# A change to a kernel

A Trainium2 kernel in Tile. Each change is traced through the code before it is run; then its result is given, and at the end why.

## The inputs

From the reference program:

~~~python
kernel_name = 'mk_prb_d1_jaxref_r8_6bbae1'
~~~

The reference program's inputs, by name, type and shape:

~~~text
L0_attn_x: float32 [32, 256, 128]
L0_attn_Wq: float32 [128, 128]
L0_attn_Wk: float32 [128, 128]
L0_attn_Wv: float32 [128, 128]
L0_attn_Wo: float32 [128, 128]
L0_ffn_ln1_w: float32 [128]
L0_ffn_ln1_b: float32 [128]
L0_ffn_in_proj_w: float32 [384, 128]
L0_ffn_in_proj_b: float32 [384]
L0_ffn_out_proj_w: float32 [128, 128]
L0_ffn_out_proj_b: float32 [128]
L0_ffn_ln2_w: float32 [128]
L0_ffn_ln2_b: float32 [128]
L0_ffn_router_w: float32 [8, 128]
L0_ffn_w1: float32 [8, 128, 256]
L0_ffn_w2: float32 [8, 256, 128]
~~~

## The kernel

This version passes the check below.

~~~python
import math
from contextlib import ExitStack
import numpy as np
import concourse.bass as bass
import concourse.tile as tile
from concourse import mybir
from concourse._compat import with_exitstack
F32 = mybir.dt.float32
AF = mybir.ActivationFunctionType
ALU = mybir.AluOpType
AX = mybir.AxisListType
PSUM = bass.MemoryType.PSUM
P = 128
NB = 32
SEQ = 256
NH, HD = 16, 8
NE, FF = 8, 256
NCHUNK = 16
EPS = 1e-5
NEG = -1.0e30
C_ID = 0
C_PAD = C_ID + P
C_VAR = C_PAD + 2 * P
C_ONE9 = C_VAR + P
C_HALF = C_ONE9 + 1
C_M4 = C_HALF + 2
C_MV = C_M4 + 4
C_CAUSAL = C_MV + P
C_IOTA = C_CAUSAL + 32
C_ALL = C_IOTA + NE
def constants():
    c = np.zeros((P, C_ALL), np.float32)
    c[:, C_ID:C_ID + P] = np.eye(P)
    for n in range(NH):
        g, m = n // 2 % 2, n // 4 * 2 + n % 2
        for d in range(HD):
            c[8 * n:8 * n + 8, C_PAD + g * P + 16 * m + d] -= 1.0 / HD
            c[8 * n + d, C_PAD + g * P + 16 * m + d] += 1.0
    for m in range(8):
        c[16 * m:16 * m + 8, C_VAR + 16 * m + 8] = 1.0 / (HD - 1)
        c[16 * m + 9, C_ONE9] = 1.0
    p = np.arange(P)
    c[p, C_HALF + (p // 16) % 2] = 1.0
    c[p, C_M4 + (p // 8) % 4] = 1.0
    c[:, C_MV:C_MV + P] = (p[:, None] // 32) == ((p[None, :] // 8) % 4)
    c[:, C_CAUSAL:C_CAUSAL + 32] = np.where(np.arange(32)[None, :] <= (p % 32)[:, None], 0.0, NEG)
    c[:, C_IOTA:C_IOTA + NE] = np.arange(NE) - NE
    return c
@with_exitstack
def block_kernel(
    ctx: ExitStack,
    tc: tile.TileContext,
    x: bass.AP,
    Wq: bass.AP,
    Wk: bass.AP,
    Wv: bass.AP,
    Wo: bass.AP,
    ln1_w: bass.AP,
    ln1_b: bass.AP,
    in_proj_w: bass.AP,
    in_proj_b: bass.AP,
    out_proj_w: bass.AP,
    out_proj_b: bass.AP,
    ln2_w: bass.AP,
    ln2_b: bass.AP,
    router_w: bass.AP,
    w1: bass.AP,
    w2: bass.AP,
    consts: bass.AP,
    out: bass.AP,
):
    nc = tc.nc
    ctx.enter_context(nc.allow_non_contiguous_dma(reason="vectors over partitions"))
    xv = x.rearrange("s (i c k) e -> i c s k e", c=4, k=4)
    ov = out.rearrange("s (i c k) e -> i c s k e", c=4, k=4)
    cp = ctx.enter_context(tc.tile_pool(name="cp", bufs=1))
    cst = cp.tile([P, C_ALL], F32, name="cst")
    nc.sync.dma_start(cst, consts)
    ident = cst[:, C_ID:C_ID + P]
    cpad = cst[:, C_PAD:C_PAD + 2 * P]
    cvar = cst[:, C_VAR:C_VAR + P]
    one9 = cst[:, C_ONE9:C_ONE9 + 1]
    half = cst[:, C_HALF:C_HALF + 2]
    maskv = cst[:, C_MV:C_MV + P]
    causal = cst[:, C_CAUSAL:C_CAUSAL + 32]
    iota = cst[:, C_IOTA:C_IOTA + NE]
    xnT = cp.tile([P, NCHUNK, 512], F32, name="xnT")
    hnT2 = cp.tile([P, NCHUNK, 512], F32, name="hnT2")
    accT = cp.tile([P, NCHUNK, 512], F32, name="accT")
    gates = cp.tile([P, NCHUNK, 4, NE], F32, name="gates")
    vec = cp.tile([P, 7], F32, name="vec")
    for n, v in enumerate((ln1_w, ln1_b, ln2_w, ln2_b)):
        nc.gpsimd.dma_start(vec[:, n:n + 1], v.rearrange("(p o) -> p o", o=1))
    nc.gpsimd.dma_start(vec[:, 4:7], in_proj_b.rearrange("(t p) -> p t", p=P))
    l1w, l1b, l2w, l2b = (vec[:, n:n + 1] for n in range(4))
    bq, bk, bv = (vec[:, n:n + 1] for n in range(4, 7))
    bout = cp.tile([P, P], F32, name="bout")
    nc.gpsimd.dma_start(bout, out_proj_b.partition_broadcast(P))
    bk4 = cp.tile([P, 4], F32, name="bk4")
    nc.vector.tensor_scalar(bk4, cst[:, C_M4:C_M4 + 4], bk, None, ALU.mult)
    one9s = cp.tile([P, 2], F32, name="one9s")
    nc.vector.tensor_scalar(one9s, half, one9, None, ALU.mult)
    mhalf = cp.tile([P, 4, 1], F32, name="mhalf")
    nc.vector.memset(mhalf, -0.5)
    w1s = cp.tile([P, NE, FF], F32, name="w1s")
    w2s = cp.tile([P, NE, 2, P], F32, name="w2s")
    wv = cp.tile([P, P], F32, name="wv")
    wo = cp.tile([P, P], F32, name="wo")
    inT = cp.tile([P, 3, P], F32, name="inT")
    outT = cp.tile([P, P], F32, name="outT")
    rT = cp.tile([P, NE], F32, name="rT")
    wqk = cp.tile([P, 2, 2, P], F32, name="wqk")
    with tc.tile_pool(name="ld", bufs=1) as ld, tc.tile_pool(name="pld", bufs=2, space=PSUM) as pld:
        ipw = ld.tile([P, 3, P], F32, name="ipw")
        nc.scalar.dma_start(ipw, in_proj_w.rearrange("(t p) e -> p t e", p=P))
        opw = ld.tile([P, P], F32, name="opw")
        nc.scalar.dma_start(opw, out_proj_w)
        rw = ld.tile([NE, P], F32, name="rw")
        nc.scalar.dma_start(rw, router_w)
        qkw = ld.tile([P, 2, P], F32, name="qkw")
        nc.scalar.dma_start(qkw[:, 0, :], Wq)
        nc.scalar.dma_start(qkw[:, 1, :], Wk)
        nc.scalar.dma_start(wv, Wv)
        nc.scalar.dma_start(wo, Wo)
        pt = pld.tile([P, 4, P], F32, tag="pt", name="pt0")
        for n in range(3):
            nc.tensor.transpose(pt[:, n, :], ipw[:, n, :], ident)
        nc.tensor.transpose(pt[:, 3, :], opw, ident)
        nc.vector.tensor_copy(inT, pt[:, 0:3, :])
        nc.vector.tensor_copy(outT, pt[:, 3, :])
        pt = pld.tile([P, 4, P], F32, tag="pt", name="pt1")
        nc.tensor.transpose(pt[:, 0, :], qkw[:, 0, :], ident)
        nc.tensor.transpose(pt[:, 1, :], qkw[:, 1, :], ident)
        nc.tensor.transpose(pt[:, 2, 0:NE], rw, ident[0:NE, 0:NE])
        qkT = ld.tile([P, 2, P], F32, name="qkT")
        nc.vector.tensor_copy(qkT, pt[:, 0:2, :])
        nc.vector.tensor_copy(rT, pt[:, 2, 0:NE])
        for n in range(2):
            pw = pld.tile([P, 2 * P], F32, tag="pt", name=f"pw{n}")
            nc.tensor.matmul(pw, qkT[:, n, :], cpad, start=True, stop=True)
            nc.vector.tensor_copy(wqk[:, n].rearrange("p g m -> p (g m)"), pw)
    def norm_stats(pool, src, tag, i):
        st = pool.tile([P, 4, 6], F32, tag="st", name=f"st{tag}{i}")
        mv = pool.tile([P, 4, 2], F32, tag="mv", name=f"mv{tag}{i}")
        for k in range(4):
            nc.vector.bn_stats(st[:, k, :], src[:, k, :])
            nc.vector.bn_aggr(mv[:, k, :], st[:, k, :])
        rs = pool.tile([P, 4, 1], F32, tag="rs", name=f"rs{tag}{i}")
        nc.gpsimd.tensor_scalar(rs, mv[:, :, 1:2], EPS, None, ALU.add)
        nc.gpsimd.tensor_tensor(rs, rs, mhalf, ALU.pow)
        return mv, rs
    def normalise(dst, src, mv, rs):
        for k in range(4):
            nc.vector.tensor_scalar(
                dst[:, k, :], src[:, k, :], mv[:, k, 0:1], rs[:, k, :], ALU.subtract, ALU.mult
            )
    with tc.tile_pool(name="a2", bufs=2) as a2, tc.tile_pool(
        name="pm", bufs=4, space=PSUM
    ) as pm, tc.tile_pool(name="psc", bufs=2, space=PSUM) as psc:
        def transposed(src, tag, i):
            pt = pm.tile([P, 4, P], F32, tag="pm", name=f"pt{tag}{i}")
            for k in range(4):
                nc.tensor.transpose(pt[:, k, :], src[:, k, :], ident)
            return pt.rearrange("p k t -> p (k t)")
        def load(i):
            xt = a2.tile([P, 4, P], F32, tag="xt", name=f"xt{i}", bufs=3)
            for c in range(4):
                nc.sync.dma_start(xt[32 * c:32 * c + 32], xv[i, c])
            return xt
        def front(i, xt):
            mv, rs = norm_stats(a2, xt, "a", i)
            xn = a2.tile([P, 4, P], F32, tag="xn", name=f"xn{i}")
            normalise(xn, xt, mv, rs)
            nc.scalar.copy(xnT[:, i, :], transposed(xn, "a", i))
            mv, rs = norm_stats(a2, xn, "b", i)
            zn = a2.tile([P, 4, P], F32, tag="zn", name=f"zn{i}", bufs=1)
            normalise(zn, xn, mv, rs)
            hT = a2.tile([P, 512], F32, tag="hT", name=f"hT{i}", bufs=1)
            nc.scalar.activation(hT, transposed(zn, "b", i), AF.Identity, bias=l1b, scale=l1w)
            nc.gpsimd.tensor_tensor(xn, xn, bout.unsqueeze(1).to_broadcast([P, 4, P]), ALU.add)
            pq = pm.tile([P, 512], F32, tag="pm", name=f"pq{i}")
            nc.tensor.matmul(pq, inT[:, 0, :], hT, start=True, stop=True)
            qT = a2.tile([P, 512], F32, tag="qT", name=f"qT{i}")
            nc.scalar.activation(qT, pq, AF.Identity, bias=bq, scale=1.0)
            pk = pm.tile([P, 512], F32, tag="pm", name=f"pk{i}")
            nc.tensor.matmul(pk, inT[:, 1, :], hT, start=True, stop=True)
            kb = a2.tile([P, 4, 512], F32, tag="kb", name=f"kb{i}")
            for j in range(4):
                m = cst[:, C_M4 + j:C_M4 + j + 1]
                if j % 2:
                    nc.scalar.activation(kb[:, j, :], pk, AF.Identity, bias=bk4[:, j:j + 1], scale=m)
                else:
                    nc.vector.tensor_scalar(kb[:, j, :], pk, bk, m, ALU.add, ALU.mult)
            vb = a2.tile([P, 4, 4, P], F32, tag="vb", name=f"vb{i}")
            for k in range(4):
                pv = pm.tile([P, 4, P], F32, tag="pm", name=f"pv{i}_{k}")
                hr = a2.tile([P, 4, 4, 32], F32, tag="hr", name=f"hr{i}_{k}")
                nc.scalar.copy(
                    hr,
                    hT[:, k * P:(k + 1) * P]
                    .rearrange("p (c t) -> p c t", t=32)
                    .unsqueeze(2)
                    .to_broadcast([P, 4, 4, 32]),
                )
                for c in range(4):
                    nc.tensor.matmul(
                        pv[:, c, :],
                        hr[:, c].rearrange("p j t -> p (j t)"),
                        inT[:, 2, :],
                        start=True,
                        stop=True,
                    )
                nc.vector.tensor_tensor(
                    vb[:, k], pv, maskv.unsqueeze(1).to_broadcast([P, 4, P]), ALU.mult
                )
            return xn, qT, kb, vb
        def attention(i, qT, kb, vb):
            po = pm.tile([P, 4, P], F32, tag="pm", name=f"po{i}")
            for gp in range(2):
                sc = psc.tile([P, 2, 4, P], F32, tag="sc", name=f"sc{i}_{gp}")
                for k in range(4):
                    for gi in range(2):
                        r = 32 * (2 * gp + gi)
                        for c in range(4):
                            o = k * P + 32 * c
                            nc.tensor.matmul(
                                sc[32 * c:32 * c + 32, gi, k, :],
                                qT[r:r + 32, o:o + 32],
                                kb[r:r + 32, :, o:o + 32],
                                start=True,
                                stop=True,
                            )
                s1 = a2.tile([P, 32, 32], F32, tag="s1", name=f"s1{i}_{gp}")
                nc.vector.tensor_tensor(
                    s1,
                    sc.rearrange("p g k (j t) -> p (g k j) t", t=32),
                    causal.unsqueeze(1).to_broadcast([P, 32, 32]),
                    ALU.add,
                )
                mx = a2.tile([P, 32, 1], F32, tag="mx", name=f"mx{i}_{gp}")
                nc.vector.tensor_reduce(mx, s1, AX.X, ALU.max)
                nc.vector.tensor_tensor(s1, s1, mx.to_broadcast([P, 32, 32]), ALU.subtract)
                pr = a2.tile([P, 32, 32], F32, tag="pr", name=f"pr{i}_{gp}")
                nc.scalar.activation(pr, s1, AF.Exp, scale=1.0 / math.sqrt(HD))
                sm = a2.tile([P, 32, 1], F32, tag="sm", name=f"sm{i}_{gp}")
                nc.vector.tensor_reduce(sm, pr, AX.X, ALU.add)
                nc.vector.reciprocal(sm, sm)
                nc.vector.tensor_tensor(pr, pr, sm.to_broadcast([P, 32, 32]), ALU.mult)
                prf = pr.rearrange("p (g k j) t -> p g k (j t)", g=2, k=4)
                for gi in range(2):
                    g = 2 * gp + gi
                    pT = a2.tile([P, 512], F32, tag="pT", name=f"pT{i}_{g}")
                    nc.scalar.copy(pT, transposed(prf[:, gi], f"p{g}_", i))
                    for k in range(4):
                        for c in range(4):
                            o = k * P + 32 * c
                            nc.tensor.matmul(
                                po[32 * g:32 * g + 32, k, 32 * c:32 * c + 32],
                                vb[:, k, c, 32 * g:32 * g + 32],
                                pT[:, o:o + 32],
                                start=True,
                                stop=True,
                            )
            oT = a2.tile([P, 4, P], F32, tag="oT", name=f"oT{i}", bufs=1)
            nc.vector.tensor_scalar(oT, po, bv, None, ALU.add)
            return oT
        def first_max(src, tag, i):
            m = a2.tile([P, 4, 1], F32, tag="m", name=f"m{tag}{i}")
            t = a2.tile([P, 4, NE], F32, tag="t", name=f"t{tag}{i}")
            oh = a2.tile([P, 4, NE], F32, tag=f"oh{tag}", name=f"oh{tag}{i}")
            io = iota.unsqueeze(1).to_broadcast([P, 4, NE])
            nc.vector.tensor_reduce(m, src, AX.X, ALU.max)
            nc.vector.tensor_tensor(t, src, m.to_broadcast([P, 4, NE]), ALU.is_equal)
            nc.vector.tensor_tensor(t, t, io, ALU.mult)
            nc.vector.tensor_reduce(m, t, AX.X, ALU.min)
            nc.vector.tensor_tensor(oh, io, m.to_broadcast([P, 4, NE]), ALU.is_equal)
            return oh
        def back(i, xt, xn, oT):
            px = pm.tile([P, 4, P], F32, tag="pm", name=f"px{i}")
            for k in range(4):
                nc.tensor.matmul(px[:, k, :], oT[:, k, :], outT, start=True, stop=True)
            x1 = a2.tile([P, 4, P], F32, tag="x1", name=f"x1{i}")
            nc.vector.tensor_tensor(x1, px, xn, ALU.add)
            nc.gpsimd.tensor_tensor(xt, xt, x1, ALU.add)
            mv, rs = norm_stats(a2, x1, "c", i)
            normalise(x1, x1, mv, rs)
            nc.scalar.activation(hnT2[:, i, :], transposed(x1, "c", i), AF.Identity, bias=l2b, scale=l2w)
            nc.scalar.copy(accT[:, i, :], transposed(xt, "d", i))
            pl = pm.tile([P, 4, NE], F32, tag="pm", name=f"pl{i}")
            for k in range(4):
                nc.tensor.matmul(pl[:, k, :], hnT2[:, i, k * P:(k + 1) * P], rT, start=True, stop=True)
            m = a2.tile([P, 4, 1], F32, tag="m", name=f"ml{i}")
            rp = a2.tile([P, 4, NE], F32, tag="rp", name=f"rp{i}")
            nc.vector.tensor_reduce(m, pl, AX.X, ALU.max)
            nc.vector.tensor_tensor(rp, pl, m.to_broadcast([P, 4, NE]), ALU.subtract)
            nc.scalar.activation(rp, rp, AF.Exp)
            sm = a2.tile([P, 4, 1], F32, tag="sl", name=f"sl{i}")
            nc.vector.tensor_reduce(sm, rp, AX.X, ALU.add)
            nc.vector.reciprocal(sm, sm)
            nc.vector.tensor_tensor(rp, rp, sm.to_broadcast([P, 4, NE]), ALU.mult)
            oh1 = first_max(rp, "f", i)
            rest = a2.tile([P, 4, NE], F32, tag="rest", name=f"rest{i}")
            nc.vector.scalar_tensor_tensor(rest, oh1, -2.0, rp, ALU.mult, ALU.add)
            oh2 = first_max(rest, "s", i)
            nc.vector.tensor_tensor(oh1, oh1, oh2, ALU.add)
            nc.vector.tensor_tensor(gates[:, i], rp, oh1, ALU.mult)
        xts = {0: load(0), 1: load(1)}
        made = {0: front(0, xts[0])}
        for e in range(NE):
            nc.gpsimd.dma_start(w1s[:, e, :], w1[e])
            nc.gpsimd.dma_start(w2s[:, e], w2[e].rearrange("(f p) h -> p f h", p=P))
        for i in range(NCHUNK):
            if i + 1 < NCHUNK:
                made[i + 1] = front(i + 1, xts[i + 1])
            xn, qT, kb, vb = made.pop(i)
            oT = attention(i, qT, kb, vb)
            back(i, xts.pop(i), xn, oT)
            if i + 2 < NCHUNK:
                xts[i + 2] = load(i + 2)
    xs_all = xnT.rearrange("p i (k c s) -> p (i k c) s", k=4, c=4)
    acc_all = accT.rearrange("p i (k c s) -> p (i k c) s", k=4, c=4)
    with tc.tile_pool(name="b1", bufs=1) as b1, tc.tile_pool(name="b2", bufs=2) as b2, tc.tile_pool(
        name="psc", bufs=3, space=PSUM
    ) as psc, tc.tile_pool(name="pav", bufs=1, space=PSUM) as pav, tc.tile_pool(
        name="pb", bufs=1, space=PSUM
    ) as pb:
        NV = 3
        vaugs = []
        for n in range(NV):
            va = b1.tile([P, 2, NH, 32], F32, tag=f"va{n}", name=f"va{n}")
            nc.gpsimd.memset(va, 0.0)
            for h in range(2):
                nc.gpsimd.memset(
                    va.rearrange("p i (m h) d -> p (i m) h d", h=2)[:, :, h, 16 + h:17 + h], 1.0
                )
            vaugs.append(va)
        mts = []
        for n in range(2):
            mt = b1.tile([P, 2, P], F32, tag=f"mt{n}", name=f"mt{n}")
            nc.gpsimd.memset(mt, 0.0)
            mts.append(mt)
        NU = 2 * NB
        xs, ot, qas, kas, pps, sqs, exs, pos, oas = {}, {}, {}, {}, {}, {}, {}, {}, {}
        def gather(s):
            xs[s] = b2.tile([P, SEQ], F32, tag="xs", name=f"xs{s}", bufs=3)
            nc.gpsimd.tensor_copy(xs[s], xs_all[:, :, s])
        def values(s):
            pv = pb.tile([P, 2, P], F32, tag="pb", name=f"bv{s}")
            for ti in range(2):
                nc.tensor.matmul(pv[:, ti, :], xs[s][:, ti * P:(ti + 1) * P], wv, start=True, stop=True)
            vo = vaugs[s % NV].rearrange("p i (m h) d -> p (i m) h d", h=2)
            pi = pv.rearrange("p i (m h d) -> p (i m) h d", h=2, d=HD)
            for h in range(2):
                nc.scalar.copy(vo[:, :, h, 8 * h:8 * h + 8], pi[:, :, h])
        def project(u):
            s, g = divmod(u, 2)
            pps[u] = pp = pb.tile([P, 2, SEQ], F32, tag="pb", name=f"pp{u}")
            for n in range(2):
                nc.tensor.matmul(pp[:, n, :], wqk[:, n, g, :], xs[s], start=(n == 0), stop=(n == 1))
            sqs[u] = sq = b2.tile([P, 2, SEQ], F32, tag="sq", name=f"sq{u}")
            nc.scalar.activation(sq, pp, AF.Square)
        def variances(u):
            pp = pps[u]
            nc.tensor.matmul(pp, cvar, sqs.pop(u), start=False, stop=True, skip_group_check=True)
            qas[u] = qa = b2.tile([P, SEQ], F32, tag="qa", name=f"qa{u}", bufs=4)
            nc.scalar.copy(qa, pp[:, 0, :])
        def keys(u):
            pp = pps.pop(u)[:, 1, :]
            kas[u] = ka = b2.tile([P, 2, SEQ], F32, tag="ka", name=f"ka{u}", bufs=4)
            nc.vector.tensor_scalar(ka[:, 0, :], pp, one9, half[:, 0:1], ALU.add, ALU.mult)
            nc.scalar.activation(ka[:, 1, :], pp, AF.Identity, bias=one9s[:, 1:2], scale=half[:, 1:2])
        def scores(t):
            sm, sT = [], []
            for x in range(2):
                if 0 <= t + LEAD + x < 8 * NU:
                    y = t + LEAD + x
                    sm.append((y, psc.tile([P, 2, SEQ], F32, tag="sm", name=f"sm{y}")))
                if 0 <= t + x < 8 * NU:
                    y = t + x
                    sT.append((y, psc.tile([P, 2, SEQ], F32, tag="sT", name=f"sT{y}")))
            for i in range(2):
                for y, sc in sm:
                    u, h, r = y // 8, y // 4 % 2, 32 * (y % 4)
                    nc.tensor.matmul(
                        sc[:, i, :], qas[u][r:r + 32, i * P:(i + 1) * P], kas[u][r:r + 32, h, :],
                        start=True, stop=True,
                    )
                for y, sc in sT:
                    u, h, r = y // 8, y // 4 % 2, 32 * (y % 4)
                    nc.tensor.matmul(
                        sc[:, i, :], kas[u][r:r + 32, h, i * P:(i + 1) * P], qas[u][r:r + 32, :],
                        start=True, stop=True,
                    )
            for y, sc in sm:
                o = 32 * (y % 4) + 16 * (y // 4 % 2) + 9
                nc.vector.tensor_reduce(mts[y // 8 % 2][:, :, o:o + 1], sc, AX.X, ALU.max, negate=True)
            for y, sc in sT:
                exs[y] = b2.tile([P, 2, SEQ], F32, tag="ex", name=f"ex{y}", bufs=10)
                nc.scalar.activation(exs[y], sc, AF.Exp, scale=1.0 / HD)
        def lessen(u):
            pm_ = pb.tile([P, 2, P], F32, tag="pb", name=f"pm{u}")
            for si in range(2):
                nc.tensor.transpose(pm_[:, si, :], mts[u % 2][:, si, :], ident)
            nc.vector.tensor_tensor(qas[u], qas[u], pm_.rearrange("p i s -> p (i s)"), ALU.add)
        def weigh(u, h):
            s, g = divmod(u, 2)
            if h == 0:
                pos[u] = pav.tile([P, SEQ], F32, tag="pav", name=f"pav{u}")
            for ti in range(2):
                for j in range(4):
                    nc.tensor.matmul(
                        pos[u][32 * j:32 * j + 32, :],
                        vaugs[s % NV][:, ti, 4 * j + 2 * g + h, :],
                        exs[8 * u + 4 * h + j][:, ti, :],
                        start=(h == 0 and ti == 0),
                        stop=(h == 1 and ti == 1),
                    )
            if h == 1:
                oas[u] = b2.tile([P, SEQ], F32, tag="oa", name=f"oa{u}")
                nc.scalar.copy(oas[u], pos.pop(u))
        def divide(u):
            s, g = divmod(u, 2)
            pt = pav.tile([P, 2, P], F32, tag="pav", name=f"pt{u}")
            oa = oas.pop(u)
            for si in range(2):
                nc.tensor.transpose(pt[:, si, :], oa[:, si * P:(si + 1) * P], ident)
            ptv = pt.rearrange("p i (j r) -> p (i j) r", r=32)
            den = b2.tile([P, 8, 2], F32, tag="den", name=f"den{u}")
            nc.vector.reciprocal(den, ptv[:, :, 16:18])
            if g == 0:
                ot[s] = b2.tile([P, 2, P], F32, tag="ot", name=f"ot{s}")
            nc.vector.tensor_tensor(
                ot[s].rearrange("p i (j g h d) -> p (i j) g h d", g=2, h=2, d=HD)[:, :, g],
                ptv[:, :, 0:16].rearrange("p a (h d) -> p a h d", d=HD),
                den.unsqueeze(3).to_broadcast([P, 8, 2, HD]),
                ALU.mult,
            )
        def turn(s):
            pt = pb.tile([P, 2, P], F32, tag="pb", name=f"po{s}")
            o = ot.pop(s)
            for si in range(2):
                nc.tensor.transpose(pt[:, si, :], o[:, si, :], ident)
            oT = b2.tile([P, SEQ], F32, tag="oT", name=f"boT{s}")
            nc.vector.tensor_copy(oT, pt.rearrange("p i s -> p (i s)"))
            return oT
        def close(s, oT):
            py = pb.tile([P, SEQ], F32, tag="pb", name=f"py{s}")
            nc.tensor.matmul(py, wo, oT, start=True, stop=True)
            nc.vector.tensor_tensor(acc_all[:, :, s], acc_all[:, :, s], py, ALU.add)
        LEAD = 14
        oTs = {}
        with tc.manual_schedule():
            gather(0)
            gather(1)
            for u in range(2):
                project(u)
                variances(u)
                keys(u)
            values(0)
            for t in range(-LEAD, 8 * NU + 20, 2):
                u, x = divmod(t, 8)
                scores(t)
                if x == 0:
                    if u % 2 == 1 and 0 <= (u - 3) // 2 < NB:
                        oTs[(u - 3) // 2] = turn((u - 3) // 2)
                    if u % 2 == 0 and 0 <= (u - 4) // 2 < NB:
                        close((u - 4) // 2, oTs.pop((u - 4) // 2))
                    if 0 <= u - 1 < NU:
                        weigh(u - 1, 1)
                if x == 2:
                    if u % 2 == 1 and 0 <= u // 2 + 1 < NB:
                        values(u // 2 + 1)
                    if 0 <= u - 1 < NU:
                        divide(u - 1)
                    if 0 <= u + 1 < NU:
                        lessen(u + 1)
                if x == 4:
                    if 2 <= u + 3 < NU:
                        project(u + 3)
                    if 0 <= u < NU:
                        weigh(u, 0)
                    if u % 2 == 0 and 0 <= u // 2 + 2 < NB:
                        gather(u // 2 + 2)
                if x == 6 and 2 <= u + 3 < NU:
                    variances(u + 3)
                    keys(u + 3)
    with tc.tile_pool(name="c2", bufs=3) as c2, tc.tile_pool(name="ph", bufs=3, space=PSUM) as ph, tc.tile_pool(
        name="pg", bufs=2, space=PSUM
    ) as pg, tc.tile_pool(name="py", bufs=2, space=PSUM) as pyp, tc.tile_pool(name="pt", bufs=1, space=PSUM) as ptp:
        for i in range(NCHUNK):
            pt = ptp.tile([NE, 4, P], F32, tag="pt", name=f"cg{i}")
            for k in range(4):
                nc.tensor.transpose(pt[:, k, :], gates[:, i, k, :], ident)
            gT = c2.tile([NE, 512], F32, tag="gT", name=f"gT{i}")
            nc.vector.tensor_copy(gT, pt.rearrange("p k t -> p (k t)"))
            y = pyp.tile([P, 512], F32, tag="y", name=f"y{i}")
            for e in range(NE):
                gb = pg.tile([P, 512], F32, tag="gb", name=f"gb{i}_{e}")
                nc.tensor.matmul(
                    gb, ident[0:NE, e:e + 1].to_broadcast([NE, P]), gT, start=True, stop=True
                )
                for f in range(2):
                    h = ph.tile([P, 512], F32, tag="h", name=f"h{i}_{e}_{f}")
                    nc.tensor.matmul(h, w1s[:, e, f * P:(f + 1) * P], hnT2[:, i, :], start=True, stop=True)
                    ge = c2.tile([P, 512], F32, tag="ge", name=f"ge{i}_{e}_{f}")
                    nc.scalar.activation(ge, h, AF.Gelu)
                    gg = c2.tile([P, 512], F32, tag="gg", name=f"gg{i}_{e}_{f}")
                    nc.vector.tensor_tensor(gg, ge, gb, ALU.mult)
                    nc.tensor.matmul(
                        y, w2s[:, e, f, :], gg, start=(e == 0 and f == 0), stop=(e == NE - 1 and f == 1)
                    )
            yo = c2.tile([P, 4, P], F32, tag="yo", name=f"yo{i}")
            nc.vector.tensor_tensor(yo.rearrange("p k t -> p (k t)"), accT[:, i, :], y, ALU.add)
            pt = ptp.tile([P, 4, P], F32, tag="pt", name=f"co{i}")
            for k in range(4):
                nc.tensor.transpose(pt[:, k, :], yo[:, k, :], ident)
            of = c2.tile([P, 4, P], F32, tag="of", name=f"of{i}")
            nc.vector.tensor_copy(of, pt)
            for c in range(4):
                nc.sync.dma_start(ov[i, c], of[32 * c:32 * c + 32])
_INS = [
    "L0_attn_x", "L0_attn_Wq", "L0_attn_Wk", "L0_attn_Wv", "L0_attn_Wo", "L0_ffn_ln1_w", "L0_ffn_ln1_b",
    "L0_ffn_in_proj_w", "L0_ffn_in_proj_b", "L0_ffn_out_proj_w", "L0_ffn_out_proj_b", "L0_ffn_ln2_w",
    "L0_ffn_ln2_b", "L0_ffn_router_w", "L0_ffn_w1", "L0_ffn_w2",
]
def kernel(**inputs):
    import concourse.bacc as _bacc
    from concourse.bass_utils import run_bass_kernel_spmd as _run
    nc = _bacc.Bacc("TRN2", target_bir_lowering=False, num_devices=1)
    arrays, args = {}, []
    for name, a in [*((n, inputs[n]) for n in _INS), ("consts", constants())]:
        a = np.ascontiguousarray(a)
        arrays[f"in_{name}_dram"] = a
        args.append(nc.dram_tensor(f"in_{name}_dram", a.shape, mybir.dt.from_np(a.dtype), kind="ExternalInput").ap())
    args.append(nc.dram_tensor("out_0_dram", (NB, SEQ, P), F32, kind="ExternalOutput").ap())
    with tile.TileContext(nc) as tc:
        block_kernel(tc, *args)
    r = _run(nc, [arrays], core_ids=[0])
    return r.results[0]["out_0_dram"]
~~~

## The check

Each version is built for the chip and then run in the instruction-level simulator with its race detector on. The run must end, and the outputs must be finite and agree with the reference within bounds. A version can fail by a data race, a semaphore race, a deadlock, NaN or inf, wrong values, a read of memory that it has not written, or a refusal by the build. The simulator fills memory that was never written with NaN and refuses most reads of bytes that still belong to an earlier tile. Tile gives a tile its slot at its first write; tiles of one tag take their slots in the order in which the code first writes them, while other ready work may be reordered; a deadlock over slots is found when the kernel is built.

## Change 1, to the kernel above

~~~diff
--- before.py
+++ after.py
@@ -5,7 +5,9 @@
 import concourse.tile as tile
 from concourse import mybir
 from concourse._compat import with_exitstack
+from concourse.ap import dram_disjoint_views
 F32 = mybir.dt.float32
+I32 = mybir.dt.int32
 AF = mybir.ActivationFunctionType
 ALU = mybir.AluOpType
 AX = mybir.AxisListType
@@ -16,6 +18,10 @@
 NH, HD = 16, 8
 NE, FF = 8, 256
 NCHUNK = 16
+NTILE = 64
+BLK = 256
+NBLK = 2 * NTILE * P // BLK + NE - 1
+ROW = P + 1
 EPS = 1e-5
 NEG = -1.0e30
 C_ID = 0
@@ -27,7 +33,11 @@
 C_MV = C_M4 + 4
 C_CAUSAL = C_MV + P
 C_IOTA = C_CAUSAL + 32
-C_ALL = C_IOTA + NE
+C_TRI = C_IOTA + NE
+C_ONES = C_TRI + P
+C_BLK = C_ONES + P
+C_BEFORE = C_BLK + NBLK
+C_ALL = C_BEFORE + NE * NE
 def constants():
     c = np.zeros((P, C_ALL), np.float32)
     c[:, C_ID:C_ID + P] = np.eye(P)
@@ -45,6 +55,11 @@
     c[:, C_MV:C_MV + P] = (p[:, None] // 32) == ((p[None, :] // 8) % 4)
     c[:, C_CAUSAL:C_CAUSAL + 32] = np.where(np.arange(32)[None, :] <= (p % 32)[:, None], 0.0, NEG)
     c[:, C_IOTA:C_IOTA + NE] = np.arange(NE) - NE
+    c[:, C_TRI:C_TRI + P] = p[:, None] < p[None, :]
+    c[:, C_ONES:C_ONES + P] = 1.0
+    c[:, C_BLK:C_BLK + NBLK] = BLK * np.arange(NBLK)
+    e = np.arange(NE)
+    c[:, C_BEFORE:C_BEFORE + NE * NE] = (e[None, :] < e[:, None]).reshape(1, -1)
     return c
 @with_exitstack
 def block_kernel(
@@ -72,7 +87,6 @@
     nc = tc.nc
     ctx.enter_context(nc.allow_non_contiguous_dma(reason="vectors over partitions"))
     xv = x.rearrange("s (i c k) e -> i c s k e", c=4, k=4)
-    ov = out.rearrange("s (i c k) e -> i c s k e", c=4, k=4)
     cp = ctx.enter_context(tc.tile_pool(name="cp", bufs=1))
     cst = cp.tile([P, C_ALL], F32, name="cst")
     nc.sync.dma_start(cst, consts)
@@ -85,9 +99,15 @@
     causal = cst[:, C_CAUSAL:C_CAUSAL + 32]
     iota = cst[:, C_IOTA:C_IOTA + NE]
     xnT = cp.tile([P, NCHUNK, 512], F32, name="xnT")
-    hnT2 = cp.tile([P, NCHUNK, 512], F32, name="hnT2")
-    accT = cp.tile([P, NCHUNK, 512], F32, name="accT")
-    gates = cp.tile([P, NCHUNK, 4, NE], F32, name="gates")
+    zx = cp.tile([P, NTILE, ROW], F32, name="zx")
+    lg = cp.tile([P, NTILE, NE], F32, name="lg")
+    dp = ctx.enter_context(tc.tile_pool(name="dp", bufs=1, space=bass.MemoryType.DRAM))
+    resd = dp.tile([NB, SEQ, P], F32, name="resd")
+    xsd = dp.tile([NBLK * BLK, ROW], F32, name="xsd")
+    ysd = dp.tile([NBLK * BLK, P], F32, name="ysd")
+    posd = dp.tile([NB, SEQ, 2], I32, name="posd")
+    xsd_views = dram_disjoint_views(xsd, 2 * NTILE)
+    rv = resd.rearrange("s (i c k) e -> i c s k e", c=4, k=4)
     vec = cp.tile([P, 7], F32, name="vec")
     for n, v in enumerate((ln1_w, ln1_b, ln2_w, ln2_b)):
         nc.gpsimd.dma_start(vec[:, n:n + 1], v.rearrange("(p o) -> p o", o=1))
@@ -102,8 +122,6 @@
     nc.vector.tensor_scalar(one9s, half, one9, None, ALU.mult)
     mhalf = cp.tile([P, 4, 1], F32, name="mhalf")
     nc.vector.memset(mhalf, -0.5)
-    w1s = cp.tile([P, NE, FF], F32, name="w1s")
-    w2s = cp.tile([P, NE, 2, P], F32, name="w2s")
     wv = cp.tile([P, P], F32, name="wv")
     wo = cp.tile([P, P], F32, name="wo")
     inT = cp.tile([P, 3, P], F32, name="inT")
@@ -264,17 +282,6 @@
             oT = a2.tile([P, 4, P], F32, tag="oT", name=f"oT{i}", bufs=1)
             nc.vector.tensor_scalar(oT, po, bv, None, ALU.add)
             return oT
-        def first_max(src, tag, i):
-            m = a2.tile([P, 4, 1], F32, tag="m", name=f"m{tag}{i}")
-            t = a2.tile([P, 4, NE], F32, tag="t", name=f"t{tag}{i}")
-            oh = a2.tile([P, 4, NE], F32, tag=f"oh{tag}", name=f"oh{tag}{i}")
-            io = iota.unsqueeze(1).to_broadcast([P, 4, NE])
-            nc.vector.tensor_reduce(m, src, AX.X, ALU.max)
-            nc.vector.tensor_tensor(t, src, m.to_broadcast([P, 4, NE]), ALU.is_equal)
-            nc.vector.tensor_tensor(t, t, io, ALU.mult)
-            nc.vector.tensor_reduce(m, t, AX.X, ALU.min)
-            nc.vector.tensor_tensor(oh, io, m.to_broadcast([P, 4, NE]), ALU.is_equal)
-            return oh
         def back(i, xt, xn, oT):
             px = pm.tile([P, 4, P], F32, tag="pm", name=f"px{i}")
             for k in range(4):
@@ -282,33 +289,24 @@
             x1 = a2.tile([P, 4, P], F32, tag="x1", name=f"x1{i}")
             nc.vector.tensor_tensor(x1, px, xn, ALU.add)
             nc.gpsimd.tensor_tensor(xt, xt, x1, ALU.add)
+            for c in range(4):
+                nc.sync.dma_start(rv[i, c], xt[32 * c:32 * c + 32])
             mv, rs = norm_stats(a2, x1, "c", i)
-            normalise(x1, x1, mv, rs)
-            nc.scalar.activation(hnT2[:, i, :], transposed(x1, "c", i), AF.Identity, bias=l2b, scale=l2w)
-            nc.scalar.copy(accT[:, i, :], transposed(xt, "d", i))
+            z = zx[:, 4 * i:4 * i + 4, 0:P]
+            normalise(z, x1, mv, rs)
+            h2 = a2.tile([P, 512], F32, tag="h2", name=f"h2{i}")
+            nc.scalar.activation(h2, transposed(z, "c", i), AF.Identity, bias=l2b, scale=l2w)
             pl = pm.tile([P, 4, NE], F32, tag="pm", name=f"pl{i}")
             for k in range(4):
-                nc.tensor.matmul(pl[:, k, :], hnT2[:, i, k * P:(k + 1) * P], rT, start=True, stop=True)
-            m = a2.tile([P, 4, 1], F32, tag="m", name=f"ml{i}")
-            rp = a2.tile([P, 4, NE], F32, tag="rp", name=f"rp{i}")
-            nc.vector.tensor_reduce(m, pl, AX.X, ALU.max)
-            nc.vector.tensor_tensor(rp, pl, m.to_broadcast([P, 4, NE]), ALU.subtract)
-            nc.scalar.activation(rp, rp, AF.Exp)
-            sm = a2.tile([P, 4, 1], F32, tag="sl", name=f"sl{i}")
-            nc.vector.tensor_reduce(sm, rp, AX.X, ALU.add)
-            nc.vector.reciprocal(sm, sm)
-            nc.vector.tensor_tensor(rp, rp, sm.to_broadcast([P, 4, NE]), ALU.mult)
-            oh1 = first_max(rp, "f", i)
-            rest = a2.tile([P, 4, NE], F32, tag="rest", name=f"rest{i}")
-            nc.vector.scalar_tensor_tensor(rest, oh1, -2.0, rp, ALU.mult, ALU.add)
-            oh2 = first_max(rest, "s", i)
-            nc.vector.tensor_tensor(oh1, oh1, oh2, ALU.add)
-            nc.vector.tensor_tensor(gates[:, i], rp, oh1, ALU.mult)
+                nc.tensor.matmul(pl[:, k, :], h2[:, k * P:(k + 1) * P], rT, start=True, stop=True)
+            nc.vector.tensor_copy(lg[:, 4 * i:4 * i + 4, :], pl)
         xts = {0: load(0), 1: load(1)}
         made = {0: front(0, xts[0])}
-        for e in range(NE):
-            nc.gpsimd.dma_start(w1s[:, e, :], w1[e])
-            nc.gpsimd.dma_start(w2s[:, e], w2[e].rearrange("(f p) h -> p f h", p=P))
+        zero = a2.tile([P, NBLK * BLK * ROW // P // 6], F32, tag="zero", name="zero", bufs=1)
+        nc.gpsimd.memset(zero, 0.0)
+        xsz = xsd.rearrange("(p n r) w -> n p (r w)", p=P, n=1)[0].rearrange("p (n w) -> n p w", n=6)
+        for n in range(6):
+            nc.gpsimd.dma_start(xsz[n], zero)
         for i in range(NCHUNK):
             if i + 1 < NCHUNK:
                 made[i + 1] = front(i + 1, xts[i + 1])
@@ -317,9 +315,10 @@
             back(i, xts.pop(i), xn, oT)
             if i + 2 < NCHUNK:
                 xts[i + 2] = load(i + 2)
-    xs_all = xnT.rearrange("p i (k c s) -> p (i k c) s", k=4, c=4)
-    acc_all = accT.rearrange("p i (k c s) -> p (i k c) s", k=4, c=4)
-    with tc.tile_pool(name="b1", bufs=1) as b1, tc.tile_pool(name="b2", bufs=2) as b2, tc.tile_pool(
+    xs_all = xnT.rearrange("p i (k c s) -> p i c k s", k=4, c=4)
+    with tc.tile_pool(name="r1", bufs=1) as r1, tc.tile_pool(name="b1", bufs=1) as b1, tc.tile_pool(
+        name="b2", bufs=2
+    ) as b2, tc.tile_pool(name="c2", bufs=2) as c2, tc.tile_pool(
         name="psc", bufs=3, space=PSUM
     ) as psc, tc.tile_pool(name="pav", bufs=1, space=PSUM) as pav, tc.tile_pool(
         name="pb", bufs=1, space=PSUM
@@ -340,10 +339,12 @@
             nc.gpsimd.memset(mt, 0.0)
             mts.append(mt)
         NU = 2 * NB
-        xs, ot, qas, kas, pps, sqs, exs, pos, oas = {}, {}, {}, {}, {}, {}, {}, {}, {}
+        xs, ot, qas, kas, pps, sqs, exs, pos, oas, res = {}, {}, {}, {}, {}, {}, {}, {}, {}, {}
         def gather(s):
             xs[s] = b2.tile([P, SEQ], F32, tag="xs", name=f"xs{s}", bufs=3)
-            nc.gpsimd.tensor_copy(xs[s], xs_all[:, :, s])
+            nc.gpsimd.tensor_copy(xs[s].rearrange("p (i c k) -> p i c k", c=4, k=4), xs_all[:, :, :, :, s])
+            res[s] = b2.tile([P, 2, P], F32, tag="res", name=f"res{s}", bufs=NB // 2 + 4)
+            nc.sync.dma_start(res[s], resd[s].rearrange("(i t) e -> t i e", t=P))
         def values(s):
             pv = pb.tile([P, 2, P], F32, tag="pb", name=f"bv{s}")
             for ti in range(2):
@@ -444,11 +445,184 @@
             nc.vector.tensor_copy(oT, pt.rearrange("p i s -> p (i s)"))
             return oT
         def close(s, oT):
-            py = pb.tile([P, SEQ], F32, tag="pb", name=f"py{s}")
-            nc.tensor.matmul(py, wo, oT, start=True, stop=True)
-            nc.vector.tensor_tensor(acc_all[:, :, s], acc_all[:, :, s], py, ALU.add)
+            py = pb.tile([P, 2, P], F32, tag="pb", name=f"py{s}")
+            for i in range(2):
+                nc.tensor.matmul(py[:, i, :], oT[:, i * P:(i + 1) * P], wo, start=True, stop=True)
+            nc.vector.tensor_tensor(res[s], res[s], py, ALU.add)
+        gt = {}
+        def r_tile(name, *shape, dt=F32):
+            gt[name] = r1.tile([P, *shape], dt, tag=name, name=name)
+            return gt[name]
+        all8 = [P, NTILE, NE]
+        io = iota.unsqueeze(1).to_broadcast(all8)
+        def over8(ap):
+            return ap.to_broadcast(all8)
+        def first_max(src, m, oh):
+            t = gt["t"]
+            yield nc.vector.tensor_reduce(m, src, AX.X, ALU.max)
+            yield nc.vector.tensor_tensor(t, src, over8(m), ALU.is_equal)
+            yield nc.vector.tensor_tensor(t, t, io, ALU.mult)
+            yield nc.vector.tensor_reduce(gt["m"], t, AX.X, ALU.min)
+            yield nc.vector.tensor_tensor(oh, io, over8(gt["m"]), ALU.is_equal)
+        def route():
+            m = r_tile("m", NTILE, 1)
+            t = r_tile("t", NTILE, NE)
+            g1, g2 = r_tile("g1", NTILE, 1), r_tile("g2", NTILE, 1)
+            oh1, oh2 = r_tile("oh1", NTILE, NE), r_tile("oh2", NTILE, NE)
+            yield nc.vector.tensor_reduce(m, lg, AX.X, ALU.max)
+            yield nc.vector.tensor_tensor(lg, lg, over8(m), ALU.subtract)
+            yield nc.scalar.activation(lg, lg, AF.Exp)
+            yield nc.vector.tensor_reduce(m, lg, AX.X, ALU.add)
+            yield nc.vector.reciprocal(m, m)
+            yield nc.vector.tensor_tensor(lg, lg, over8(m), ALU.mult)
+            yield from first_max(lg, g1, oh1)
+            yield nc.vector.scalar_tensor_tensor(lg, oh1, -2.0, lg, ALU.mult, ALU.add)
+            yield from first_max(lg, g2, oh2)
+            a, b = r_tile("cnt0", NTILE, NE), r_tile("cnt1", NTILE, NE)
+            yield nc.vector.tensor_tensor(a, oh1, oh2, ALU.add)
+            d = 1
+            while d < NTILE:
+                yield nc.vector.tensor_tensor(b[:, d:], a[:, d:], a[:, 0:NTILE - d], ALU.add)
+                yield nc.gpsimd.tensor_copy(b[:, 0:d], a[:, 0:d])
+                a, b = b, a
+                d *= 2
+            pc = pb.tile([P, 2, NE], F32, tag="pb", name="pc")
+            nc.tensor.matmul(pc[:, 0, :], cst[:, C_TRI:C_TRI + P], a[:, NTILE - 1, :], start=True, stop=True)
+            nc.tensor.matmul(pc[:, 1, :], cst[:, C_ONES:C_ONES + P], a[:, NTILE - 1, :], start=True, stop=True)
+            n8 = r_tile("n8", 2, NE)
+            yield nc.vector.tensor_copy(n8, pc)
+            cmp1 = r_tile("cmp1", NE, NBLK)
+            blks = cst[:, C_BLK:C_BLK + NBLK]
+            yield nc.vector.tensor_tensor(
+                cmp1,
+                n8[:, 1, :].unsqueeze(2).to_broadcast([P, NE, NBLK]),
+                blks.unsqueeze(1).to_broadcast([P, NE, NBLK]),
+                ALU.is_gt,
+            )
+            nb = r_tile("nb", NE, 1)
+            yield nc.vector.tensor_reduce(nb, cmp1, AX.X, ALU.add)
+            yield nc.vector.tensor_scalar(nb, nb, float(BLK), None, ALU.mult)
+            cmp2 = r_tile("cmp2", NE, NE)
+            before = cst[:, C_BEFORE:C_BEFORE + NE * NE].rearrange("p (a b) -> p a b", b=NE)
+            yield nc.vector.tensor_tensor(
+                cmp2, before, nb.rearrange("p e o -> p o e").to_broadcast([P, NE, NE]), ALU.mult
+            )
+            base = r_tile("base", NE, 1)
+            yield nc.vector.tensor_reduce(base, cmp2, AX.X, ALU.add)
+            yield nc.vector.tensor_tensor(nb, base, nb, ALU.add)
+            yield nc.vector.tensor_tensor(
+                cmp1.rearrange("p e n -> p (e n)").rearrange("p (n e) -> p n e", e=NE),
+                blks.unsqueeze(2).to_broadcast([P, NBLK, NE]),
+                nb.rearrange("p e o -> p o e").to_broadcast([P, NBLK, NE]),
+                ALU.is_ge,
+            )
+            eb = r_tile("eb", NBLK, 1)
+            yield nc.vector.tensor_reduce(
+                eb, cmp1.rearrange("p e n -> p (e n)").rearrange("p (n e) -> p n e", e=NE), AX.X, ALU.add
+            )
+            ebi = r_tile("ebi", NBLK, 1, dt=I32)
+            yield nc.vector.tensor_scalar(ebi, eb, float(NE - 1), None, ALU.min)
+            yield nc.vector.tensor_tensor(
+                n8[:, 0, :], n8[:, 0, :], base.rearrange("p e o -> p (e o)"), ALU.add
+            )
+            yield nc.vector.tensor_scalar(n8[:, 0, :], n8[:, 0, :], -1.0, None, ALU.add)
+            yield nc.vector.tensor_tensor(a, a, n8[:, 0:1, :].to_broadcast(all8), ALU.add)
+            posi = r_tile("posi", NTILE, 2, dt=I32)
+            for n, oh in enumerate((oh1, oh2)):
+                yield nc.vector.tensor_tensor(oh, oh, a, ALU.mult)
+                yield nc.vector.tensor_reduce(m, oh, AX.X, ALU.add)
+                yield nc.vector.tensor_copy(posi[:, :, n:n + 1], m)
+            posv = posd.rearrange("s (i c k) u -> c s i (k u)", c=4, k=4)
+            for c in range(4):
+                nc.sync.dma_start(
+                    posv[c], posi[32 * c:32 * c + 32].rearrange("p (i k) u -> p i (k u)", k=4)
+                )
+            posb = r_tile("posb", NB, 2, 2, dt=I32)
+            for ti in range(2):
+                nc.sync.dma_start(
+                    posb[:, :, ti, :], posd[:, ti * P:(ti + 1) * P, :].rearrange("s t u -> t s u")
+                )
+            for n in range(2):
+                yield nc.gpsimd.tensor_copy(zx[:, :, P:ROW], gt[f"g{n + 1}"])
+                for k in range(NTILE):
+                    yield nc.gpsimd.indirect_dma_start(
+                        xsd_views[n * NTILE + k],
+                        bass.IndirectOffsetOnAxis(ap=posi[:, k, n:n + 1], axis=0),
+                        zx[:, k, :],
+                        None,
+                    )
+        xb, wb, hb, yb = {}, {}, {}, {}
+        def fetch(n):
+            xb[n] = c2.tile([P, 2, ROW], F32, tag="xb", name=f"xb{n}", bufs=5)
+            nc.sync.dma_start(xb[n], xsd[n * BLK:(n + 1) * BLK].rearrange("(p j) w -> p j w", j=2))
+            e = nc.sync.value_load(gt["ebi"][0:1, n, :], min_val=0, max_val=NE - 1)
+            w1b = c2.tile([P, FF], F32, tag="w1b", name=f"w1b{n}", bufs=5)
+            w2b = c2.tile([P, 2, P], F32, tag="w2b", name=f"w2b{n}", bufs=5)
+            nc.sync.dma_start(w1b, w1[bass.ds(e, 1)].rearrange("o p f -> p (o f)"))
+            nc.sync.dma_start(w2b, w2[bass.ds(e, 1)].rearrange("o (f p) h -> p (o f) h", p=P))
+            wb[n] = w1b, w2b
+        def enter(n):
+            px = psc.tile([P, 2, P], F32, tag="sT", name=f"px{n}")
+            for j in range(2):
+                nc.tensor.transpose(px[:, j, :], xb[n][:, j, 0:P], ident)
+            hb[n] = c2.tile([P, BLK], F32, tag="xT", name=f"xT{n}")
+            nc.scalar.activation(
+                hb[n], px.rearrange("p j t -> p (j t)"), AF.Identity, bias=l2b, scale=l2w
+            )
+        def hidden(n):
+            ph = psc.tile([P, 2, BLK], F32, tag="sm", name=f"ph{n}")
+            xT = hb.pop(n)
+            for f in range(2):
+                nc.tensor.matmul(ph[:, f, :], wb[n][0][:, f * P:(f + 1) * P], xT, start=True, stop=True)
+            yb[n] = c2.tile([P, 2, BLK], F32, tag="ge", name=f"ge{n}")
+            nc.scalar.activation(yb[n], ph, AF.Gelu)
+        def leave(n):
+            pe = psc.tile([P, 2, P], F32, tag="sT", name=f"pe{n}")
+            ge, w2b = yb.pop(n), wb.pop(n)[1]
+            for j in range(2):
+                for f in range(2):
+                    nc.tensor.matmul(
+                        pe[:, j, :], ge[:, f, j * P:(j + 1) * P], w2b[:, f, :], start=(f == 0), stop=(f == 1)
+                    )
+            ye = c2.tile([P, 2, P], F32, tag="ye", name=f"ye{n}", bufs=3)
+            x = xb.pop(n)
+            nc.vector.tensor_tensor(ye, pe, x[:, :, P:ROW].to_broadcast([P, 2, P]), ALU.mult)
+            nc.sync.dma_start(ysd[n * BLK:(n + 1) * BLK].rearrange("(p j) h -> p j h", j=2), ye)
+        def experts():
+            for n in range(4):
+                fetch(n)
+            for n in range(-2, NBLK):
+                if n >= 0 and n + 4 < NBLK:
+                    fetch(n + 4)
+                if n + 2 < NBLK:
+                    enter(n + 2)
+                if 0 <= n + 1 < NBLK:
+                    hidden(n + 1)
+                if n >= 0:
+                    leave(n)
+        def combine(ss):
+            for n in range(2):
+                for s in ss:
+                    for ti in range(2):
+                        yield nc.gpsimd.indirect_dma_start(
+                            res[s][:, ti, :],
+                            None,
+                            ysd,
+                            bass.IndirectOffsetOnAxis(ap=gt["posb"][:, s, ti, n:n + 1], axis=0),
+                            compute_op=ALU.add,
+                        )
+            for s in ss:
+                nc.sync.dma_start(out[s].rearrange("(i t) e -> t i e", t=P), res.pop(s))
         LEAD = 14
         oTs = {}
+        todo = []
+        done = 0
+        def some(n):
+            while n > 0 and todo:
+                if next(todo[0], None) is None:
+                    todo.pop(0)
+                else:
+                    n -= 1
         with tc.manual_schedule():
             gather(0)
             gather(1)
@@ -457,14 +631,23 @@
                 variances(u)
                 keys(u)
             values(0)
+            todo.append(route())
             for t in range(-LEAD, 8 * NU + 20, 2):
                 u, x = divmod(t, 8)
+                if u == NU // 2 and x == 0:
+                    some(1000)
+                    experts()
+                some((2, 1, 1, 0)[x // 2] if t < 96 else (3, 3, 2, 0)[x // 2])
                 scores(t)
                 if x == 0:
                     if u % 2 == 1 and 0 <= (u - 3) // 2 < NB:
                         oTs[(u - 3) // 2] = turn((u - 3) // 2)
                     if u % 2 == 0 and 0 <= (u - 4) // 2 < NB:
                         close((u - 4) // 2, oTs.pop((u - 4) // 2))
+                        if u >= NU // 2:
+                            ss = [done, done + 1] if done + 1 <= (u - 4) // 2 else [done]
+                            todo.append(combine(ss))
+                            done += len(ss)
                     if 0 <= u - 1 < NU:
                         weigh(u - 1, 1)
                 if x == 2:
@@ -484,40 +667,11 @@
                 if x == 6 and 2 <= u + 3 < NU:
                     variances(u + 3)
                     keys(u + 3)
-    with tc.tile_pool(name="c2", bufs=3) as c2, tc.tile_pool(name="ph", bufs=3, space=PSUM) as ph, tc.tile_pool(
-        name="pg", bufs=2, space=PSUM
-    ) as pg, tc.tile_pool(name="py", bufs=2, space=PSUM) as pyp, tc.tile_pool(name="pt", bufs=1, space=PSUM) as ptp:
-        for i in range(NCHUNK):
-            pt = ptp.tile([NE, 4, P], F32, tag="pt", name=f"cg{i}")
-            for k in range(4):
-                nc.tensor.transpose(pt[:, k, :], gates[:, i, k, :], ident)
-            gT = c2.tile([NE, 512], F32, tag="gT", name=f"gT{i}")
-            nc.vector.tensor_copy(gT, pt.rearrange("p k t -> p (k t)"))
-            y = pyp.tile([P, 512], F32, tag="y", name=f"y{i}")
-            for e in range(NE):
-                gb = pg.tile([P, 512], F32, tag="gb", name=f"gb{i}_{e}")
-                nc.tensor.matmul(
-                    gb, ident[0:NE, e:e + 1].to_broadcast([NE, P]), gT, start=True, stop=True
-                )
-                for f in range(2):
-                    h = ph.tile([P, 512], F32, tag="h", name=f"h{i}_{e}_{f}")
-                    nc.tensor.matmul(h, w1s[:, e, f * P:(f + 1) * P], hnT2[:, i, :], start=True, stop=True)
-                    ge = c2.tile([P, 512], F32, tag="ge", name=f"ge{i}_{e}_{f}")
-                    nc.scalar.activation(ge, h, AF.Gelu)
-                    gg = c2.tile([P, 512], F32, tag="gg", name=f"gg{i}_{e}_{f}")
-                    nc.vector.tensor_tensor(gg, ge, gb, ALU.mult)
-                    nc.tensor.matmul(
-                        y, w2s[:, e, f, :], gg, start=(e == 0 and f == 0), stop=(e == NE - 1 and f == 1)
-                    )
-            yo = c2.tile([P, 4, P], F32, tag="yo", name=f"yo{i}")
-            nc.vector.tensor_tensor(yo.rearrange("p k t -> p (k t)"), accT[:, i, :], y, ALU.add)
-            pt = ptp.tile([P, 4, P], F32, tag="pt", name=f"co{i}")
-            for k in range(4):
-                nc.tensor.transpose(pt[:, k, :], yo[:, k, :], ident)
-            of = c2.tile([P, 4, P], F32, tag="of", name=f"of{i}")
-            nc.vector.tensor_copy(of, pt)
-            for c in range(4):
-                nc.sync.dma_start(ov[i, c], of[32 * c:32 * c + 32])
+            some(1000)
+            while done < NB:
+                todo.append(combine([done]))
+                some(1000)
+                done += 1
 _INS = [
     "L0_attn_x", "L0_attn_Wq", "L0_attn_Wk", "L0_attn_Wv", "L0_attn_Wo", "L0_ffn_ln1_w", "L0_ffn_ln1_b",
     "L0_ffn_in_proj_w", "L0_ffn_in_proj_b", "L0_ffn_out_proj_w", "L0_ffn_out_proj_b", "L0_ffn_ln2_w",
~~~

### Trace

1. Hunks in order.
   - Constants: `NTILE`=64, `BLK`=256, `NBLK`=71, `ROW`=129. `cst` gains a triangle, ones, block starts and a before-matrix.
   - `cp` drops `hnT2`, `accT`, `gates`, `w1s`, `w2s` and gains `zx`, `lg`. DRAM pool `dp` adds `resd`, `xsd`, `ysd`, `posd`, plus `xsd_views`.
   - `back` stores `xt` to `resd`, normalises into `zx`, and copies logits to `lg`. `zero` clears `xsd`.
   - Second phase: new `xs_all` order, `res` with 20 slots, transposed `close`, generator `route`, `experts`, `combine`, driver `some`. PSUM tags `pb`, `sm`, `sT` are reused.
   - The dense expert loop is removed.

2. Constants. NBLK = 16384/256 + 7 = 71. The worst sum of ceilings over 8 experts is floor((16384 + 8·255)/256) = 71, so the rows suffice. C_ALL = 687+128+128+71+64 = 1078, which is 4312 B.

3. SBUF.
   - `cp`: 4312+32768+33024+2048 plus 5732 for the small tiles, about 77.9 KB.
   - `r1` is about 15.3 KB. `b1` is 12288+2048 = 14336.
   - `b2`: 3072+20480+4096+4096+8192+20480+2048+128+2048+2048 = 66688.
   - `c2`: 5160+5120+5120+2048+4096+3072 = 24616.
   - The sum is about 198.8 KB against about 208 KiB usable (the Trainium skill's SBUF page). The first phase adds about 98 KB to `cp`. Space closes.
   - PSUM: `psc` has two 2 KiB tags times 3 = 6 banks, plus `pav` 1 and `pb` 1, giving 8.

4. Zero fill. `xsd` has 18176 rows; (p r) gives r=142, and 142·129 = 18318 = 6·3053. `zero` is 71·256·129//128//6 = 3053 columns. All of `xsd` is covered.

5. `back`. `z = zx[:, 4*i:4*i+4, 0:P]` receives the normalised rows, with `x1` left intact. Column 128 is written later by `tensor_copy(zx[:, :, P:ROW], ...)` before each scatter round. `xt` is read by a DMA after the GpSimd add. With bufs=3, `load(i+2)` needs a slot only after `back(i)`, so no cycle arises. `lg[:, 4i:4i+4]` is filled for all 16 chunks.

6. Sequence order. `xnT[:, i]` is laid out (k c s). The new copy puts (i c k) in `xs[s]`, the natural token order. Queries and keys share it, and this attention has no mask. In `close`, `oT[:, i*P:(i+1)*P]` as stationary with `wo` moving gives token rows by features, matching `resd[s].rearrange("(i t) e -> t i e")`. The copy has three free dims on each side: legal.

7. Routing arithmetic.
   - Scan steps d=1,2,4,8,16,32 swap `a`,`b` and write all of `b` each time (`b[:, d:]` and `b[:, 0:d]`). `a` ends as the inclusive count per tile.
   - `C_TRI` has p_in < p_out, an exclusive sum over partitions; `C_ONES` gives totals. The two matmuls use disjoint columns of one bank and neither accumulates later, so the second start clearing bits does no harm.
   - Position = inclusive + earlier partitions + base − 1. For the first token of expert 0 this is 1+0+0−1 = 0. The maximum is below 18176, exact in fp32. A token's two choices name different experts, since `oh1 * -2` removes the first, so positions are unique.
   - `before[a,b]` = b<a gives `base`; `nb` becomes the end. 256·n ≥ end counted over e gives the expert of block n; tail blocks give 8, clamped to 7.
   - Gates: `g1` and `g2` are the first and second maxima of the softmax, the same values the old `gates` held, not renormalised.

8. Is `cmp1` overwritten while still needed? It is reduced into `nb` first, then rewritten as [n,e] and reduced into `eb`. Both are on VectorE with Tile tracking, so the order is kept.

9. `pc` in one-slot tag `pb`: could it open while `pp` is live? `pp` lives from x==4 (`project`) to x==6 (`keys`). `some` runs at the head of each trip and gets 0 at x==6. The two `pc` matmuls and the copy to `n8` fall inside one `next`. No slot cycle.

10. Driver. `next(todo[0], None) is None` pops on exhaustion, and each yield carries an instruction handle. `some(1000)` at u=32, x=0 finishes `route` (under 200 yields) before `experts()`, so `gt["ebi"]` and `gt["posb"]` exist.

11. `experts` slots. Fetches 0..3 come first; n=0 fetches 4, making five live `xb`, bufs=5. n=1 fetches 5 after `leave(0)`. At n=0 `enter(2)` has `xT1` live and `xT0` finished, bufs=2. `hidden(1)` has `ge0` live, bufs=2. The last trip, n=70, only leaves. PSUM tiles close inside each function.

12. Expert values. Block row 2p+j sits at column j·128+p of `xT`; `pe[:, j]` partition p is row 2p+j, and the store uses "(p j) h". `w2b[:, f]` holds rows f·128+p, matching `ph[:, f]`. Padding rows are zero, so Gelu input is finite and gate 0 gives 0. `pe` groups run one after another in the bank.

13. `res` slots. `gather(1)` runs twice (u=-2, x=4 gives index 1); the first `res1` has no reader and frees. `gather(20)` is at u=36, x=4 and needs one of sequences 0..19 gone. `combine([0,1])` is appended at u=32 and has 8 yields: 3+2 at u=32, 3 at u=33, with stores issued at u=33, x=2. Closed before the need. Later, one gather per two u meets two or fewer pops per two u, with room to spare.

14. Is any sequence combined before `close`? At j=(u−32)/2, c=14+j and done=2j; pairs go while 2j+1 ≤ 14+j, so j ≤ 13 (pair 26,27, c=27). Then 28, 29, 30, 31 go singly as each closes, the last at u=66, x=0. The loop reaches t=530 (u=66, x=2). The final `some(1000)` drains it. All 32 outputs are stored.

15. Accumulating gathers. The Trainium skill's DMA page demands a wait between an accumulate and another access of its bytes. n=0 and n=1 on `res[s][:, ti, :]` are tracked accesses of one tile, so Tile puts the wait. Cast is absent and accumulate is issued from GpSimd, as that page requires. Destination rows are unique.

16. Scatters. 128 writes go through `xsd_views`, each with 128 distinct indices, which meets the unique-index rule of the same page. Across scatters the rows are disjoint too, so dropping their mutual order is sound. Whether the views still conflict with `xsd` itself (zero fill before, `fetch` after) depends on `dram_disjoint_views`, whose body is not printed. `posd` and `ysd` go through ordinary tracked tiles.

17. Weighing. No printed line gives a wrong value, an unfilled byte or a slot cycle. The riskiest access is `fetch` reading `xsd` after scatters made through `xsd_views[n * NTILE + k]`. The views are derived from the same tile, and `experts()` follows `some(1000)` in program order; the remaining doubt is the helper. The forecast is a pass.

Verdict before the run: it passes the check (chance of passing: 78 in 100).

### Result

The version passed the check. It also gave the right result on a Trainium2 chip.

## Why change 1 passed

A near version deadlocked:

~~~text
DeadlockException: Deadlock detected!
Tile xs7_6840 (needed by I-6841, InstTensorCopy from kernel.py::345) is waiting for a slot of tag 'xs' of pool 'b2' (bufs=3); all of that tag's slots are held by xs4_6069, xs5_6326, xs6_6581.
Tile pc_6200 (needed by I-6201, InstMatmult from kernel.py::490) is waiting for a slot of tag 'pb' of pool 'pb' (bufs=1); all of that tag's slots are held by pp8_6186.
If the tiles on a line above must be live at the same time, raise bufs= for their tag or give some of them another tag.
  line 690, in kernel: with tile.TileContext(nc) as tc:
~~~

From that version to this one:

~~~diff
--- before.py
+++ after.py
@@ -316,5 +316,5 @@
             if i + 2 < NCHUNK:
                 xts[i + 2] = load(i + 2)
-    xs_all = xnT.rearrange("p i (k c s) -> p (i k c) s", k=4, c=4)
+    xs_all = xnT.rearrange("p i (k c s) -> p i c k s", k=4, c=4)
     with tc.tile_pool(name="r1", bufs=1) as r1, tc.tile_pool(name="b1", bufs=1) as b1, tc.tile_pool(
         name="b2", bufs=2
@@ -343,5 +343,5 @@
         def gather(s):
             xs[s] = b2.tile([P, SEQ], F32, tag="xs", name=f"xs{s}", bufs=3)
-            nc.gpsimd.tensor_copy(xs[s], xs_all[:, :, s])
+            nc.gpsimd.tensor_copy(xs[s].rearrange("p (i c k) -> p i c k", c=4, k=4), xs_all[:, :, :, :, s])
             res[s] = b2.tile([P, 2, P], F32, tag="res", name=f"res{s}", bufs=NB // 2 + 4)
             nc.sync.dma_start(res[s], resd[s].rearrange("(i t) e -> t i e", t=P))
@@ -638,5 +638,5 @@
                     some(1000)
                     experts()
-                some(1 if t < 96 else 2)
+                some((2, 1, 1, 0)[x // 2] if t < 96 else (3, 3, 2, 0)[x // 2])
                 scores(t)
                 if x == 0:
~~~

The kernel is easiest to break at the one-slot PSUM tag `pb`. `project` opens `pp` at x=4, and `variances` and `keys` finish with it only at x=6. `some` runs at the head of each trip, so any yield spent at the head of x=6 falls between them.

The near version used `some(1 if t < 96 else 2)`. `route` has 30 yields before `pc` (6+5+1+5+1+12), so the 31st `next` comes at t = −14+60 = 46, which is u=5, x=6. `project(8)` ran at u=5, x=4. The `pc` matmul is then issued ahead of the TensorE matmul in `variances(8)`, yet needs the slot of `pp8`. The message says exactly this: pc_6200 waits on `pb`, held by pp8_6186. The `xs7` line is likely a follow-on, since readers of `xs4` to `xs6` stand behind the blocked work.

Here `(2, 1, 1, 0)[x // 2]` and `(3, 3, 2, 0)[x // 2]` give 0 at x=6. The 31st yield falls at u=6, x=0, after `keys(8)`; the two matmuls and the copy to `n8` share one `next`.

The rule comes from code and message: under `tc.manual_schedule()`, a one-slot tile must have no instruction left on an engine behind the next tile's first write on that engine.

The other differing lines set token order; the old (i k c) order would mismatch `resd` (not run).

The trace in hindsight. The forecast was right. Step 9 decided it: it asked whether `pc` could open while `pp` is live, and closed on the 0 at x==6.

Step 3, "adds about 98 KB": the first-phase tiles sum to 99,028 B, which still fits.

Step 10, "`some(1000)` at u=32, x=0 finishes `route`": `route` has 179 yields; 54 are spent before t=96 and 8 per u after, so it ends at u=27, x=2, and that call finds nothing left.

Step 16 rested on the unprinted body of `dram_disjoint_views`. The pass settles, for this run, that `fetch` sees the scattered rows; the chip result agrees.

To carry over. When a generator's steps are interleaved into a manually scheduled loop and one step takes a tile of a one-slot tag, count its yields to find the trip where it lands, and check that no other tile of that tag is still open across that point.
